# A change to a kernel

A Trainium2 kernel in Tile for eight cores. Each change is traced through the code before it is run; then its result is given, and at the end why.

## The reference

~~~python
import numpy as np
import jax
import jax.numpy as jnp
def _softmax(x, axis=-1):
    return jax.nn.softmax(x, axis=axis)
def _gelu(x):
    return jax.nn.gelu(x, approximate=True)
def _silu(x):
    return jax.nn.silu(x)
def _sigmoid(x):
    return jax.nn.sigmoid(x)
def _layernorm(x, axis=-1, eps=1e-5):
    m = jnp.mean(x, axis=axis, keepdims=True)
    v = jnp.var(x, axis=axis, keepdims=True)
    return (x - m) / jnp.sqrt(v + eps)
def _scatter_add(tgt, idx, src, axis=0):
    return tgt.at[idx].add(src)
def _segment_sum(src, seg, n):
    return jax.ops.segment_sum(src, seg, n)
kernel_name = 'mk_rec_standalone_d1_rec_40f637'
def setup_float32(seed: int = 0):
    np.random.seed(seed)
    _w = jnp.asarray
    def _rec_inputs():
        import jax
        import jax.numpy as jnp
        _rk = jax.random.key(0)
        r_x = 7.22013e-05 + 1.00017 * jax.random.normal(jax.random.fold_in(_rk, 1), (4096, 512), jnp.float32)
        return r_x
    r_x = _rec_inputs()
    def _L0_rec_setup():
        import jax, jax.numpy as jnp
        import numpy as np
        IN, H1, H2, H3, H4, OUT = (512, 2048, 2048, 1024, 512, 1)
        key = jax.random.key(0)
        ks = jax.random.split(key, 12)
        def lin(k, fan_in, fan_out):
            bound = 1.0 / np.sqrt(fan_in)
            k1, k2 = jax.random.split(k)
            W = jax.random.uniform(k1, (fan_out, fan_in), jnp.float32, -bound, bound)
            b = jax.random.uniform(k2, (fan_out,), jnp.float32, -bound, bound)
            return (W, b)
        x = jax.random.normal(ks[0], (16384, IN), jnp.float32)
        cross_w = jnp.ones((IN,), jnp.float32)
        cross_b = jnp.zeros((IN,), jnp.float32)
        W1, b1 = lin(ks[1], IN, H1)
        W2, b2 = lin(ks[2], H1, H2)
        W3, b3 = lin(ks[3], H2, H3)
        W4, b4 = lin(ks[4], H3, H4)
        Wo, bo = lin(ks[5], H4, OUT)
        return {'x': x, 'cross_w': cross_w, 'cross_b': cross_b, 'W1': W1, 'b1': b1, 'W2': W2, 'b2': b2, 'W3': W3, 'b3': b3, 'W4': W4, 'b4': b4, 'Wo': Wo, 'bo': bo}
    _L0_rec_all = _L0_rec_setup()
    _L0_rec_in = {k: v for k, v in _L0_rec_all.items() if k in ('cross_w', 'cross_b', 'W1', 'b1', 'W2', 'b2', 'W3', 'b3', 'W4', 'b4', 'Wo', 'bo', )}
    del _L0_rec_all
    return {
        "r_x": r_x,
        "L0_rec_cross_w": _L0_rec_in["cross_w"],
        "L0_rec_cross_b": _L0_rec_in["cross_b"],
        "L0_rec_W1": _L0_rec_in["W1"],
        "L0_rec_b1": _L0_rec_in["b1"],
        "L0_rec_W2": _L0_rec_in["W2"],
        "L0_rec_b2": _L0_rec_in["b2"],
        "L0_rec_W3": _L0_rec_in["W3"],
        "L0_rec_b3": _L0_rec_in["b3"],
        "L0_rec_W4": _L0_rec_in["W4"],
        "L0_rec_b4": _L0_rec_in["b4"],
        "L0_rec_Wo": _L0_rec_in["Wo"],
        "L0_rec_bo": _L0_rec_in["bo"],
    }
def reference_float32(r_x, L0_rec_cross_w, L0_rec_cross_b, L0_rec_W1, L0_rec_b1, L0_rec_W2, L0_rec_b2, L0_rec_W3, L0_rec_b3, L0_rec_W4, L0_rec_b4, L0_rec_Wo, L0_rec_bo):
    import jax
    import jax.numpy as jnp
    def _L0_rec_ref(x, cross_w, cross_b, W1, b1, W2, b2, W3, b3, W4, b4, Wo, bo):
        import jax, jax.numpy as jnp
        import numpy as np
        IN, H1, H2, H3, H4, OUT = (512, 2048, 2048, 1024, 512, 1)
        xw = x @ cross_w
        h = x * xw[:, None] + cross_b + x
        h = jax.nn.relu(h @ W1.T + b1)
        h = jax.nn.relu(h @ W2.T + b2)
        h = jax.nn.relu(h @ W3.T + b3)
        h = jax.nn.relu(h @ W4.T + b4)
        return h @ Wo.T + bo
    y = _L0_rec_ref(r_x, L0_rec_cross_w, L0_rec_cross_b, L0_rec_W1, L0_rec_b1, L0_rec_W2, L0_rec_b2, L0_rec_W3, L0_rec_b3, L0_rec_W4, L0_rec_b4, L0_rec_Wo, L0_rec_bo)
    return y
_drawn_inputs = setup_float32
def setup_float32(seed=0):
    import zlib
    import numpy as np
    out = dict(_drawn_inputs(seed))
    spreads = {'L0_rec_cross_w': (1.0, 0.2), 'L0_rec_cross_b': (0.0, 0.8)}
    factors = {'L0_rec_b1': 27.041, 'L0_rec_b2': 8.0, 'L0_rec_b3': 8.0, 'L0_rec_b4': 4.327}
    for name, (base, spread) in spreads.items():
        noise = np.random.default_rng([zlib.crc32(name.encode()), seed]).standard_normal(out[name].shape)
        drawn = base * np.exp(spread * noise) if base else spread * noise
        out[name] = jnp.asarray(drawn.astype(out[name].dtype))
    for name, factor in factors.items():
        out[name] = (out[name] * factor).astype(out[name].dtype)
    return out
def setup_inputs():
    return {k: jnp.asarray(v).astype(jnp.bfloat16) for k, v in setup_float32(0).items()}
def reference(**inputs):
    out = reference_float32(**{k: v.astype(jnp.float32) for k, v in inputs.items()})
    return jax.tree.map(lambda v: v.astype(jnp.bfloat16), out)
~~~

## The kernel

This version passes the check below. Lines that stand in the diff are not repeated here, as marked.

~~~python
from concourse import mybir
BF = mybir.dt.bfloat16
F32 = mybir.dt.float32
ACT = mybir.ActivationFunctionType
ALU = mybir.AluOpType
ET = mybir.EngineType
P = 128
T = 512
H = 256
def input_shard_spec():
    return {"r_x": (("core_a", "core_b", "hbm"), None)}
def kernel(tc, ins, outs):
    nc = tc.nc
    out = outs[0]
    x = ins["r_x"]
# ... lines 16 to 35 stand in the diff
        load_w1(0, 256)
        nc.sync.dma_start_transpose(out=xT[1][:], in_=x[H:T, :])
        load_w1(256, 256)
        load_w1(512, 256)
        load_w1(768, 256)
        load_w1(1024, 512)
        load_w1(1536, 512)
        raws = []
        for Wl, pairs in ((W2, 8), (W3, 4)):
            for i in range(pairs):
                t = rp.tile([P, 16, 2 * P], BF, name="raw", tag="raw")
                nc.sync.dma_start_transpose(out=t[:], in_=Wl[i * 256 : (i + 1) * 256, :])
                raws.append(t)
        w4 = rp.tile([P, 8, T], BF, name="w4", tag="raw")
        nc.sync.dma_start_transpose(out=w4[:], in_=W4[:, :])
        crow = cp.tile([8, P], BF, name="crow")
        nc.gpsimd.dma_start(out=crow[0:4, :], in_=ins["L0_rec_cross_w"][:].rearrange("(k p) -> k p", p=P))
        nc.gpsimd.dma_start(out=crow[4:8, :], in_=ins["L0_rec_cross_b"][:].rearrange("(k p) -> k p", p=P))
        ident = cp.tile([64, 64], BF, name="ident")
        nc.gpsimd.memset(ident[:], 1.0)
        nc.gpsimd.affine_select(
            out=ident[:], in_=ident[:], compare_op=ALU.is_equal, fill=0.0, base=0,
            pattern=[[-1, 64]], channel_multiplier=1,
        )
        prow = cp.tile([64, P], BF, name="prow")
        off = {}
        r = 0
        for n in ("b1", "b2", "b3", "b4", "Wo"):
            v = ins["L0_rec_" + n]
            src = v[:, :].flatten() if n == "Wo" else v[:]
            k = src.shape[0] // P
            nc.gpsimd.dma_start(out=prow[r : r + k, :], in_=src.rearrange("(k p) -> k p", p=P))
            off[n] = r
            r += k
        npar = r
        bo = cp.tile([1, 1], BF, name="bo")
        nc.gpsimd.dma_start(out=bo[:], in_=ins["L0_rec_bo"][:].unsqueeze(1))
        z = cp.tile([P, T], BF, name="z")
        nc.vector.memset(z[:], 0.0)
        warm = bank()
        for _ in range(6):
            nc.tensor.matmul(warm[:], lhsT=z[:, 0:P], rhs=z[:], start=True, stop=True)
        zf = cp.tile([P, 1], F32, name="zf")
        nc.scalar.activation(zf[:], z[:, 0:1], ACT.Relu)
        cps = bank(BF, 8)
        nc.tensor.transpose(cps[:], crow[:], ident[0:8, 0:8])
        cwb = cp.tile([P, 8], BF, name="cwb")
        nc.vector.tensor_copy(cwb[:], cps[:])
        cbb = cwb[:, 4:8]
# ... lines 85 to 92 stand in the diff
                nc.tensor.matmul(xw[:, 0:H], lhsT=cwb[:, k : k + 1].to_broadcast([P, P]), rhs=xT[s][:, k, :], start=k == 0, stop=k == 3)
            return xw
        def widen(s, xw):
# ... lines 96 to 102 stand in the diff
                else:
                    nc.gpsimd.tensor_scalar(
                        out=h0[s][:, k, :], in0=t[:], scalar1=cbf[:, k : k + 1], scalar2=None, op0=ALU.add
                    )
        par = cp.tile([P, 64], F32, name="par")
        parb = cp.tile([P, 64], BF, name="parb")
# ... lines 109 to 117 stand in the diff
            for m in (0, 1):
# ... lines 119 to 125 stand in the diff
            ps = bank(n=2)
            for m in (0, 1):
                for k in range(4):
                    nc.tensor.matmul(
                        ps[:, m : m + 1], lhsT=w1[m][:, k, :], rhs=cbb[:, k : k + 1], start=k == 0, stop=k == 3,
                        skip_group_check=True,
# ... lines 132 to 239 stand in the diff
        x1w = cross(1)
        p01 = l1(0, 1, xT)
# ... lines 242 to 286 stand in the diff
                nc.scalar.activation(o, i, ACT.Relu, bias=b)
            else:
                nc.vector.tensor_scalar(out=o, in0=i, scalar1=b, scalar2=0.0, op0=ALU.add, op1=ALU.max)
        wo = off["Wo"]
        one = cp.tile([P, P], BF, name="one")
        nc.gpsimd.memset(one[:], 0.0)
        nc.gpsimd.memset(one[:, 0:1], 1.0)
        wo3 = cp.tile([P, P], BF, name="wo3")
        nc.gpsimd.memset(wo3[:], 0.0)
# ... lines 296 to 325 stand in the diff
        h4 = [cp.tile([P, sl.stop - sl.start], BF, name="h4_%d" % i) for i, sl in enumerate(pieces)]
        def block3(i):
# ... lines 328 to 339 stand in the diff
        def out_z(i, first):
            sl = pieces[i]
            nc.tensor.matmul(
                py[i][:, 0 : sl.stop - sl.start], lhsT=one[:], rhs=z4[:, sl], start=first, stop=not first
            )
        def out_h(i, first):
            n = pieces[i].stop - pieces[i].start
            nc.tensor.matmul(py[i][:, 0:n], lhsT=wo3[:], rhs=h4[i][:], start=first, stop=not first)
        out_h(1, True)
        out_z(1, False)
        out_z(0, True)
        out_h(0, False)
        out_z(2, True)
        out_h(2, False)
        mine = cp.tile([1, T], BF, name="mine")
        for i in (1, 0, 2):
            sl = pieces[i]
            n = sl.stop - sl.start
            if i == 0:
                nc.scalar.activation(mine[:, sl], py[i][0:1, 0:n], ACT.Identity, bias=bof[:])
            else:
                nc.vector.tensor_scalar(out=mine[:, sl], in0=py[i][0:1, 0:n], scalar1=bof[:], scalar2=None, op0=ALU.add)
        every = cp.tile([1, 8, T], BF, name="every")
        with tc.collective(replica_groups=[list(range(8))], shared_outs=[every[:]], sems=1) as cc:
            (recv,) = cc.sems
            inc = cc.remote_dma_broadcast_einops(every[:], mine[:], remote_sem=recv, repeat="R p f -> S p R f")
            cc.wait_inc(recv, inc, acquire=[every[:]])
        nc.sync.dma_start(out=out[:, :].flatten().rearrange("(o t) -> o t", o=1), in_=every[:].rearrange("p r f -> p (r f)"))
~~~

## The check

Each version is built for the chip and then run in the instruction-level simulator with its race detector on. The run must end, and the outputs must be finite and agree with the reference within bounds. A version can fail by a data race, a semaphore race, a deadlock, NaN or inf, wrong values, a read of memory that it has not written, or a refusal by the build. The simulator fills memory that was never written with NaN and refuses most reads of bytes that still belong to an earlier tile. Tile gives a tile its slot at its first write; tiles of one tag take their slots in the order in which the code first writes them, while other ready work may be reordered; a deadlock over slots is found when the kernel is built. The race detector takes semaphore waits and drains, with what follows from them, as order. Queue order serves between TensorE's matmuls and transposes, except in the row-tile case below; on another engine it does not order a compute instruction's write after an earlier compute instruction's read, whatever the distance. It also counts as data races, when nothing orders them, two engines on one PSUM bank and 32-partition quadrant, reads included; two matmuls from different row tiles of one tiling mode into one bank and quadrant; and two Pool instructions in which different Q7 cores both read or both write the same 16 partitions, the cores being counted from each operand's start partition. A wait on an engine's compute instruction covers its earlier compute instructions. Most reads of SBUF or PSUM bytes last written under another tensor's name are refused, padding included.

## Change 1, to the kernel above

~~~diff
--- before.py
+++ after.py
@@ -16,20 +16,30 @@
     W1, W2, W3, W4 = [ins["L0_rec_W%d" % i] for i in (1, 2, 3, 4)]
     with (
         tc.sbuf_pool(name="const", bufs=1) as cp,
-        tc.sbuf_pool(name="raw", bufs=4) as rp,
+        tc.sbuf_pool(name="raw", bufs=6) as rp,
         tc.sbuf_pool(name="sums", bufs=2) as sp,
+        tc.sbuf_pool(name="first", bufs=4) as gp,
+        tc.sbuf_pool(name="left", bufs=1) as lp,
+        tc.sbuf_pool(name="right", bufs=2) as ip,
+        tc.sbuf_pool(name="small", bufs=1) as qp,
         tc.sbuf_pool(name="tmp", bufs=2) as tp,
         tc.sbuf_pool(name="scl", bufs=4) as hp,
+        tc.sbuf_pool(name="out", bufs=3) as yp,
         tc.psum_pool(name="ps", bufs=8) as pp,
         tc.manual_schedule(),
     ):
         def bank(dtype=F32, n=T, p=P):
             return pp.tile([p, n], dtype, name="ps", tag="ps")
-        xT = [cp.tile([P, 4, H], BF, name="xT%d" % s) for s in (0, 1)]
+        def four(t, o, n):
+            return t[:, o : o + 4 * n].rearrange("p (k n) -> p k n", k=4)
+        xh = ip.tile([P, 8 * T], BF, name="right12", tag="right12")
+        xT = [four(xh, s * 4 * H, H) for s in (0, 1)]
         w1 = []
+        wlow = rp.tile([P, 8 * T], BF, name="wlow", tag="raw")
+        whigh = rp.tile([P, 8 * T], BF, name="whigh", tag="raw")
         def load_w1(r, n):
-            t = cp.tile([P, 4, n], BF, name="w1_%d" % r)
-            nc.sync.dma_start_transpose(out=t[:], in_=W1[r : r + n, :])
+            t = four(whigh, 4 * (r - 1024), n) if n == T else four(wlow, 4 * r, n)
+            nc.sync.dma_start_transpose(out=t, in_=W1[r : r + n, :])
             for m in range(n // P):
                 w1.append(t[:, :, m * P : (m + 1) * P])
         nc.sync.dma_start_transpose(out=xT[0][:], in_=x[0:H, :])
@@ -85,8 +95,10 @@
         nc.tensor.matmul(warm[:, 0:H], lhsT=z[:, 0:P], rhs=z[:, 0:H], start=True, stop=True)
         cbf = cp.tile([P, 4], F32, name="cbf")
         nc.vector.tensor_copy(cbf[:], cps[:, 4:8])
-        xw1 = cp.tile([P, 2, H], F32, name="xw1")
-        h0 = [cp.tile([P, 4, H], BF, name="h0_%d" % s) for s in (0, 1)]
+        xl = ip.tile([P, 8 * T // 2], F32, name="right12", tag="right12")
+        xw1 = xl[:, 0:T].rearrange("p (s t) -> p s t", s=2)
+        l1t = xl[:, T : 3 * T]
+        h0 = [four(xh, (2 + s) * 4 * H, H) for s in (0, 1)]
         def cross(s):
             xw = bank()
             for k in range(4):
@@ -96,7 +108,7 @@
             nc.scalar.activation(xw1[:, s, :], xw[:, 0:H], ACT.Identity, bias=1.0)
         def scale(s, ks):
             for k in ks:
-                t = hp.tile([P, H], F32, name="h0t")
+                t = hp.tile([P, H], F32, name="h0t", tag="h0t")
                 nc.vector.tensor_tensor(out=t[:], in0=xw1[:, s, :], in1=xT[s][:, k, :], op=ALU.mult)
                 if k:
                     nc.scalar.activation(h0[s][:, k, :], t[:], ACT.Identity, bias=cbf[:, k : k + 1])
@@ -109,9 +121,8 @@
         def params():
             pt = bank(BF, 64)
             nc.tensor.transpose(pt[:, :npar], prow[:npar, :], ident[:npar, :npar])
-            nc.vector.tensor_copy(parb[:, :npar], pt[:, :npar])
             nc.vector.tensor_copy(par[:, :npar], pt[:, :npar])
-        h1 = cp.tile([P, 16, T], BF, name="h1")
+            return pt
         c1 = cp.tile([P, 2], F32, name="c1")
         def l1(j, s, rhs):
             ps = bank()
@@ -119,7 +130,7 @@
                 for k in range(4):
                     nc.tensor.matmul(
                         ps[:, m * H : (m + 1) * H], lhsT=w1[2 * j + m][:, k, :], rhs=rhs[s][:, k, :],
-                        start=k == 0, stop=k == 3, skip_group_check=True,
+                        start=m == k == 0, stop=k == 3, skip_group_check=True,
                     )
             return ps
         def l1_bias():
@@ -132,108 +143,253 @@
                     )
             return ps
         def l1_unscaled(ps, s):
-            t = cp.tile([P, 2, H], F32, name="l1t%d" % s)
+            t = l1t[:, s * T : (s + 1) * T].rearrange("p (m t) -> p m t", m=2)
             nc.vector.tensor_tensor(
-                out=t[:], in0=ps[:].rearrange("p (m t) -> p m t", m=2),
+                out=t, in0=ps[:].rearrange("p (m t) -> p m t", m=2),
                 in1=xw1[:, s : s + 1, :].to_broadcast([P, 2, H]), op=ALU.mult,
             )
             return t
+        def half(h, m, c):
+            return h[:, m // 2, 2 * c + m % 2, :]
         def l1_evac(src, j, s, bias):
             for m in (0, 1):
                 nc.scalar.activation(
-                    h1[:, 2 * j + m, s * H : (s + 1) * H], src[:, m * H : (m + 1) * H], ACT.Relu,
+                    half(h1, 2 * j + m, s), src[:, m * H : (m + 1) * H], ACT.Relu,
                     bias=bias[:, m : m + 1],
                 )
         def l1_b(j):
             b = off["b1"] + 2 * j
             return par[:, b : b + 2]
-        def dsum_a(h, j, d):
-            nc.vector.tensor_tensor(
-                out=d[:, 0, :], in0=h[:, 2 * j, H:T], in1=h[:, 2 * j + 1, H:T], op=ALU.subtract
-            )
-        def dsum_b(h, j, d):
-            b11, b21, b22 = h[:, 2 * j, 0:H], h[:, 2 * j + 1, 0:H], h[:, 2 * j + 1, H:T]
-            nc.vector.tensor_tensor(out=d[:, 2, :], in0=b11, in1=b22, op=ALU.add)
-            nc.vector.tensor_tensor(out=d[:, 1, :], in0=b21, in1=b11, op=ALU.subtract)
-            dsum_a(h, j, d)
-            nc.vector.tensor_tensor(
-                out=d[:, 3:5, :], in0=h[:, 2 * j : 2 * j + 2, 0:H], in1=h[:, 2 * j : 2 * j + 2, H:T], op=ALU.add
-            )
-        d1 = [cp.tile([P, 5, H], BF, name="d1_%d" % j) for j in range(8)]
-        d2 = [cp.tile([P, 5, H], BF, name="d2_%d" % j) for j in range(8)]
+        FORMS = (
+            (0, 0, 1, 1, ALU.add), (1, 0, 0, 0, ALU.subtract), (0, 0, 0, 1, ALU.add), (1, 0, 1, 1, ALU.add),
+            (0, 1, 1, 1, ALU.subtract),
+        )
+        class Right:
+            def __init__(self, h, d):
+                self.h, self.d = h, d
+                self.in12 = self.in5 = None
+            def t13(self, j):
+                nc.vector.tensor_tensor(
+                    out=self.d[:, j, 0:2, :], in0=self.h[:, j, 2:4, :], in1=self.h[:, j, 0:3:2, :], op=ALU.subtract
+                )
+            def t2(self, j):
+                nc.vector.tensor_tensor(
+                    out=self.d[:, j, 2, :], in0=self.h[:, j, 3, :], in1=self.d[:, j, 0, :], op=ALU.subtract
+                )
+            def t4(self, j):
+                nc.vector.tensor_tensor(
+                    out=self.d[:, j, 3, :], in0=self.h[:, j, 1, :], in1=self.d[:, j, 2, :], op=ALU.subtract
+                )
+            def tsum(self, j):
+                self.t13(j)
+                self.t2(j)
+                self.t4(j)
+            def inner12(self, k, lo, hi, eng):
+                if self.in12 is None:
+                    self.in12 = ip.tile([P, 8 * T], BF, name="right12", tag="right12")[:].rearrange(
+                        "p (x k n t) -> p x k n t", x=2, k=4, n=4
+                    )
+                h = self.h[:, 2 * k : 2 * k + 2, lo:hi, :].rearrange("p r x (c t) -> p x r c t", c=2)
+                self.four(self.in12[:, lo:hi, k], h, eng)
+            def inner5(self, k, eng):
+                if self.in5 is None:
+                    self.in5 = ip.tile([P, 4 * T], BF, name="right5", tag="right5")[:].rearrange(
+                        "p (k n t) -> p k n t", k=4, n=4
+                    )
+                d = self.d[:, 2 * k : 2 * k + 2, 0:1, :].rearrange("p r x (c t) -> p x r c t", c=2)
+                self.four(self.in5[:, k : k + 1], d, eng)
+            def four(self, o, b, eng):
+                eng.tensor_tensor(out=o[:, :, 0:2, :], in0=b[:, :, :, 1, :], in1=b[:, :, 0, :, :], op=ALU.subtract)
+                eng.tensor_tensor(out=o[:, :, 2, :], in0=b[:, :, 1, 1, :], in1=o[:, :, 0, :], op=ALU.subtract)
+                eng.tensor_tensor(out=o[:, :, 3, :], in0=b[:, :, 1, 0, :], in1=o[:, :, 2, :], op=ALU.subtract)
+        h1 = cp.tile([P, 8, 4, H], BF, name="h1")
+        da, db = [cp.tile([P, 8, 4, H], BF, name=n) for n in ("da", "db")]
+        R1 = Right(h1, da)
         class WSums:
             def __init__(self, t):
-                n = t.shape[1] // 2
-                self.t, self.n = t, n
-                self.s = sp.tile([P, 5, 8, P], BF, name="ws", tag="ws")
+                self.t, self.n = t, t.shape[1] // 2
+                self.s = {}
                 self.a = [[t[:, c::2, r * P : (r + 1) * P] for c in (0, 1)] for r in (0, 1)]
-            def pool(self):
-                a = self.a
-                nc.gpsimd.tensor_tensor(out=self.s[:, 4, : self.n], in0=a[0][1], in1=a[1][1], op=ALU.subtract)
-            def vec(self, n):
-                a = self.a
-                l, r, op = (
-                    (a[0][0], a[1][1], ALU.add),
-                    (a[1][0], a[0][0], ALU.subtract),
-                    (a[0][0], a[0][1], ALU.add),
-                    (a[1][0], a[1][1], ALU.add),
-                )[n]
-                nc.vector.tensor_tensor(out=self.s[:, n, : self.n], in0=l, in1=r, op=op)
-        def prod(n, ps, lhs, rhs, start, stop):
-            for k in range(n):
+            def sum(self, n, eng):
+                pool = gp if n == 1 else sp
+                self.s[n] = pool.tile([P, 8, P], BF, name="s%d" % n, tag="s%d" % n)
+                a, s = self.a, self.get
+                i0, i1, op = {
+                    1: lambda: (a[1][0], a[1][1], ALU.add), 2: lambda: (s(1), a[0][0], ALU.subtract),
+                    3: lambda: (a[0][0], a[1][0], ALU.subtract), 4: lambda: (a[0][1], s(2), ALU.subtract),
+                }[n]()
+                eng.tensor_tensor(out=s(n), in0=i0, in1=i1, op=op)
+            def get(self, n):
+                return self.s[n][:, : self.n, :]
+        class Left:
+            def __init__(self, wa, wb, kind, tag=None):
+                self.w, self.kind = (wa, wb), kind
+                self.x = x = 2 if kind == 12 else 1
+                tag = tag or ("left12" if kind == 12 else "left5")
+                self.s = lp.tile([P, 4 * x * T], BF, name=tag, tag=tag)[:].rearrange(
+                    "p (n k x m) -> p n k x m", n=4, k=4, x=x
+                )
+            def a(self, i, r):
+                w = self.w[i]
+                if self.kind == 5:
+                    return w.get(1)[:, r::2, :].unsqueeze(2)
+                return w.t[:, :, 0:P].rearrange("p (k r x) m -> p r k x m", r=2, x=2)[:, r, :, : self.x, :]
+            def sum(self, n, eng):
+                s, a = self.s, self.a
+                i0, i1, op = {
+                    1: lambda: (a(1, 0), a(1, 1), ALU.add), 2: lambda: (s[:, 0], a(0, 0), ALU.subtract),
+                    3: lambda: (a(0, 0), a(1, 0), ALU.subtract), 4: lambda: (a(0, 1), s[:, 1], ALU.subtract),
+                }[n]()
+                eng.tensor_tensor(out=s[:, n - 1], in0=i0, in1=i1, op=op)
+        COL, STEP, HOP = 0.000512, 0.068, 0.1
+        def cost(n):
+            return STEP + n * 0.00052
+        class Flow:
+            def __init__(self, ve):
+                self.pe, self.ve = 0.0, ve
+                self.jobs, self.outs, self.n = [], [], 0
+            def job(self, key, n, fn, at=0.0, prio=0, ops=1):
+                self.n += 1
+                self.jobs.append((prio, self.n, key, cost(n) + (ops - 1) * STEP, at, fn))
+                self.jobs.sort(key=lambda j: j[:2])
+            def run(self, j):
+                self.jobs.remove(j)
+                j[5]()
+                self.ve = max(self.ve, j[4]) + j[3]
+            def need(self, *keys):
+                for j in [j for j in self.jobs if j[2] in keys]:
+                    if j in self.jobs:
+                        self.run(j)
+            def fill(self, upto):
+                while self.jobs:
+                    ready = [j for j in self.jobs if j[4] <= self.ve]
+                    if not ready:
+                        at = min(j[4] for j in self.jobs)
+                        if at >= upto:
+                            return
+                        self.ve = at
+                        continue
+                    if self.ve + ready[0][3] > upto + SLACK:
+                        return
+                    self.run(ready[0])
+            def vec(self, r, n, out, in0, in1, op=ALU.add):
+                self.fill(r)
+                nc.vector.tensor_tensor(out=out, in0=in0, in1=in1, op=op)
+                self.ve = max(self.ve, r) + cost(n)
+            def copy(self, o, i, r=None):
+                r = max(r or 0.0, self.pe) + HOP
+                self.flush(r)
+                nc.scalar.copy(o, i)
+                return r + 0.3
+            def out(self, r, fn, then=None):
+                self.outs.append((r, fn, then))
+            def flush(self, r):
+                while self.outs and self.outs[0][0] <= r:
+                    t, fn, then = self.outs.pop(0)
+                    fn()
+                    if then:
+                        then(t + 0.5)
+        SLACK = 0.15
+        F = Flow(0.0)
+        def f32t(name):
+            return tp.tile([P, H], F32, name=name, tag=name)
+        def small(name):
+            return qp.tile([P, P], F32, name=name, tag=name)
+        def matmuls(ps, lhs, rhs, ks, n, start):
+            for k in ks:
                 nc.tensor.matmul(
-                    ps[:, 0:H], lhsT=lhs(k), rhs=rhs(k), start=start and k == 0, stop=stop and k == n - 1,
-                    skip_group_check=True,
-                )
-        def pair(ws, h, d, hn, i, b0, nxt, dn, late, stored=None):
-            t, s = ws.t, ws.s
-            lo, hi = 2 * i, 2 * i + 1
-            bl, bh = par[:, b0 + lo : b0 + lo + 1], par[:, b0 + hi : b0 + hi + 1]
-            def f32t(n):
-                return tp.tile([P, H], F32, name=n, tag=n)
-            if nxt:
-                nxt.pool()
-            pa, pb, pc = bank(), bank(), bank()
-            prod(ws.n, pb, lambda k: s[:, 3, k, :], lambda k: h[:, 2 * k, 0:H], True, True)
-            s2 = f32t("s2")
-            nc.scalar.copy(s2[:], pb[:, 0:H])
-            late()
-            if nxt:
-                nxt.vec(3)
-            prod(ws.n, pa, lambda k: s[:, 2, k, :], lambda k: h[:, 2 * k + 1, H:T], True, True)
-            s5 = f32t("s5")
-            nc.scalar.copy(s5[:], pa[:, 0:H])
-            q = f32t("q")
-            nc.vector.tensor_tensor(out=q[:], in0=s2[:], in1=s5[:], op=ALU.add)
-            if nxt:
-                nxt.vec(2)
-            prod(ws.n, pc, lambda k: s[:, 0, k, :], lambda k: d[k][:, 2, :], True, True)
-            v = f32t("v")
-            nc.vector.tensor_tensor(out=v[:], in0=pc[:, 0:H], in1=q[:], op=ALU.subtract)
-            if nxt:
-                nxt.vec(0)
-            prod(ws.n, pb, lambda k: t[:, 2 * k + 1, P : 2 * P], lambda k: d[k][:, 1, :], False, True)
-            nc.scalar.activation(hn[:, hi, 0:H], pb[:, 0:H], ACT.Relu, bias=bh)
-            if nxt:
-                nxt.vec(1)
-            prod(ws.n, pa, lambda k: t[:, 2 * k, 0:P], lambda k: d[k][:, 0, :], False, True)
-            nc.scalar.activation(hn[:, lo, H:T], pa[:, 0:H], ACT.Relu, bias=bl)
-            if stored:
-                stored(1, 0)
-                stored(0, 1)
-                block3(1)
-            prod(ws.n, pb, lambda k: s[:, 4, k, :], lambda k: d[k][:, 4, :], False, True)
-            u = f32t("u")
-            nc.vector.tensor_tensor(out=u[:], in0=v[:], in1=pb[:, 0:H], op=ALU.add)
-            nc.scalar.activation(hn[:, lo, 0:H], u[:], ACT.Relu, bias=bl)
-            prod(ws.n, pa, lambda k: s[:, 1, k, :], lambda k: d[k][:, 3, :], False, True)
-            y = f32t("y")
-            nc.vector.tensor_tensor(out=y[:], in0=v[:], in1=pa[:, 0:H], op=ALU.add)
-            nc.scalar.activation(hn[:, hi, H:T], y[:], ACT.Relu, bias=bh)
-            if stored:
-                stored(0, 0)
-                stored(1, 1)
-            return lambda: dn and dsum_b(hn, i, dn[i])
+                    ps, lhsT=lhs(k), rhs=rhs(k), start=start and k == 0, stop=k == n - 1, skip_group_check=True
+                )
+                F.pe += rhs(k).shape[-1] * COL
+        def inner(x, X, L, R, i):
+            al, ar, bl, br = [X[p][:, q * P : (q + 1) * P] for p in "ab" for q in (0, 1)]
+            lone = x == 2
+            S = lambda n: lambda k: L.s[:, n - 1, k, i, :]
+            A = lambda p, r: lambda k: L.a(p, r)[:, k, i, :]
+            src = R.d[:, :, 0, :] if x == 5 else R.h[:, :, x - 1, :]
+            B = lambda r, c: lambda k: src[:, 2 * k + r, c * P : (c + 1) * P]
+            D = lambda n: lambda k: (R.in5 if x == 5 else R.in12[:, x - 1])[:, k, {1: 0, 3: 1, 2: 2, 4: 3}[n], :]
+            f, u1, u2 = [small("%s%d" % (n, x)) for n in ("f", "u", "w")]
+            mul = lambda ps, lhs, rhs, start=False: matmuls(ps, lhs, rhs, range(4), 4, start)
+            mul(bl, A(0, 0), B(0, 0), lone)
+            if lone:
+                f1 = small("f0")
+                F.copy(f1[:], bl)
+            else:
+                F.copy(al, bl)
+            yield
+            mul(ar, S(1), D(1))
+            F.copy(f[:], ar)
+            yield
+            mul(bl, S(2), D(2))
+            F.copy(u1[:], bl)
+            yield
+            mul(al, A(0, 1), B(1, 0))
+            if lone:
+                F.vec(F.pe + HOP, P, al, f1[:], al)
+            yield
+            mul(ar, S(4), B(1, 1))
+            F.vec(F.pe + HOP, P, ar, u1[:], ar)
+            yield
+            mul(bl, S(3), D(3))
+            t = F.copy(u2[:], bl)
+            yield
+            mul(bl, A(1, 1), D(4))
+            F.vec(max(t, F.pe + HOP), P, br, u2[:], f[:])
+            yield
+        class Pair:
+            def __init__(self, key, ws, R, hn, i, b0, X):
+                self.key, self.ws, self.R, self.hn, self.i, self.X = key, ws, R, hn, i, X
+                self.lo, self.hi = 2 * i, 2 * i + 1
+                self.bl, self.bh = [par[:, b0 + m : b0 + m + 1] for m in (self.lo, self.hi)]
+                self.t = {}
+                self.at = {}
+                self.start2 = True
+            def mul(self, m, ps, start, ks=None):
+                ws, h, d, t = self.ws, self.R.h, self.R.d, self.ws.t
+                s = {3: 4, 5: 1, 6: 2, 7: 3}.get(m)
+                F.need((self.key, s))
+                lhs = {
+                    1: lambda k: t[:, 2 * k, 0:P], 2: lambda k: t[:, 2 * k + 1, 0:P],
+                    4: lambda k: t[:, 2 * k + 1, P : 2 * P],
+                }.get(m, lambda k: ws.get(s)[:, k, :])
+                rhs = {
+                    1: lambda k: h[:, k, 0, :], 2: lambda k: h[:, k, 1, :], 3: lambda k: h[:, k, 3, :],
+                    4: lambda k: d[:, k, 3, :], 5: lambda k: d[:, k, 0, :], 6: lambda k: d[:, k, 2, :],
+                    7: lambda k: d[:, k, 1, :],
+                }[m]
+                matmuls(ps, lhs, rhs, ks or range(ws.n), ws.n, start)
+            def out(self, r, c, src, t):
+                def fn():
+                    nc.scalar.activation(
+                        half(self.hn, self.hi if r else self.lo, c), src, ACT.Relu,
+                        bias=self.bh if r else self.bl,
+                    )
+                F.out(t, fn, lambda t: self.done(r, c, t))
+            def done(self, r, c, t):
+                pass
+            def hold(self, n):
+                self.t[n] = f32t("c%d" % n)
+                self.at[n] = F.copy(self.t[n][:], self.X[1 if n > 5 else n], None)
+            def add(self, r, c, n, src, t):
+                y = yp.tile([P, H], F32, name="y", tag="y")
+                F.vec(max(t, self.at[n]), H, y[:], self.t[n][:], src)
+                self.out(r, c, y[:], F.ve + HOP)
+            def step(self, m, part=None):
+                n = self.ws.n
+                ks = {None: range(n), 0: range(n // 2), 1: range(n // 2, n)}[part]
+                X = self.X[{1: 1, 5: 5, 2: 2, 6: 1, 3: 5, 7: 1, 4: 1}[m]]
+                self.mul(m, X, m in (1, 5) or m == 2 and self.start2, ks)
+                if part == 0:
+                    return
+                if m in (6, 7):
+                    self.hold(m)
+                if m == 3:
+                    self.add(0, 1, 6, X, F.pe + HOP)
+                if m == 7:
+                    self.add(1, 1, 7, self.t[5][:], 0.0)
+                if m == 4:
+                    self.out(1, 0, X, F.pe + HOP)
         x0w = cross(0)
         widen(0, x0w)
         p00 = l1(0, 0, xT)
@@ -242,45 +398,211 @@
         scale(0, (0, 1))
         widen(1, x1w)
         scale(0, (2, 3))
-        scale(1, range(4))
-        params()
+        scale(1, (0,))
+        pt = params()
+        scale(1, (1, 2, 3))
         pb1 = l1_bias()
         b = off["b1"]
         nc.vector.tensor_tensor(out=c1[:], in0=pb1[:], in1=par[:, b : b + 2], op=ALU.add)
+        nc.vector.tensor_copy(parb[:, :npar], pt[:, :npar])
+        J = 3
+        h2 = cp.tile([P, 8, 4, H], BF, name="h2")
+        scratch = h2[:].rearrange("p j n t -> p (j n) t")
+        lsum = scratch[:, 10:15, :].rearrange("p n (k m) -> p n k m", k=2)
+        rsum = scratch[:, 0:10, :].rearrange("p (a k) t -> p a k t", k=2)
+        la = [[w1[2 * J + r][:, c::2, :] for c in (0, 1)] for r in (0, 1)]
+        for n in (3, 2, 0, 4, 1):
+            f = FORMS[n]
+            nc.gpsimd.tensor_tensor(out=lsum[:, n], in0=la[f[0]][f[1]], in1=la[f[2]][f[3]], op=f[4])
+        def l1_rsums():
+            for o, s0, k0, s1, k1, op in ((0, 0, 0, 1, 1, ALU.add), (1, 0, 1, 0, 0, ALU.subtract), (2, 1, 0, 1, 1, ALU.subtract)):
+                nc.vector.tensor_tensor(out=rsum[:, o], in0=h0[s0][:, k0::2, :], in1=h0[s1][:, k1::2, :], op=op)
+            nc.vector.tensor_tensor(
+                out=scratch[:, 6:10, :], in0=h0[0][:], in1=h0[1][:], op=ALU.add
+            )
+        def l1_mul(n, ps, start):
+            lhs, rhs = {
+                1: (lsum[:, 0], rsum[:, 0]), 2: (lsum[:, 3], h0[0][:, 0::2, :]), 3: (la[0][0], rsum[:, 2]),
+                4: (la[1][1], rsum[:, 1]), 5: (lsum[:, 2], h0[1][:, 1::2, :]),
+                6: (lsum[:, 1], [rsum[:, 3, 0, :], rsum[:, 4, 0, :]]), 7: (lsum[:, 4], [rsum[:, 3, 1, :], rsum[:, 4, 1, :]]),
+            }[n]
+            for k in (0, 1):
+                nc.tensor.matmul(
+                    ps[:, 0:H], lhsT=lhs[:, k, :], rhs=rhs[k] if n > 5 else rhs[:, k, :],
+                    start=start and k == 0, stop=k == 1, skip_group_check=True,
+                )
+        def l1_out(r, c, src):
+            m = 2 * J + r
+            b = off["b1"] + m
+            nc.scalar.activation(half(h1, m, c), src, ACT.Relu, bias=par[:, b : b + 1])
         r0 = l1_unscaled(p00, 0)
-        l1_evac(r0[:].rearrange("p m t -> p (m t)"), 0, 0, c1)
         r1 = l1_unscaled(p01, 1)
         l1_evac(l1(1, 0, h0), 1, 0, l1_b(1))
-        l1_evac(r1[:].rearrange("p m t -> p (m t)"), 0, 1, c1)
+        l1_evac(r0.rearrange("p m t -> p (m t)"), 0, 0, c1)
         l1_evac(l1(2, 0, h0), 2, 0, l1_b(2))
-        dsum_b(h1, 0, d1[0])
-        l1_evac(l1(1, 1, h0), 1, 1, l1_b(1))
-        dsum_b(h1, 1, d1[1])
-        l1_evac(l1(2, 1, h0), 2, 1, l1_b(2))
-        dsum_b(h1, 2, d1[2])
-        ws = WSums(raws[0])
-        ws.pool()
-        for j in range(3, 8):
-            for half in (0, 1):
-                l1_evac(l1(j, half, h0), j, half, l1_b(j))
-            if j < 7:
-                dsum_b(h1, j, d1[j])
+        l1_evac(r1.rearrange("p m t -> p (m t)"), 0, 1, c1)
+        l1_rsums()
+        e1, e2 = l1(1, 1, h0), l1(2, 1, h0)
+        pb, pa, pc = bank(), bank(), bank()
+        c, q, v = [hp.tile([P, H], F32, name=n, tag="h0t")[:] for n in ("lc", "lq", "lv")]
+        l1_mul(2, pb, True)
+        l1_mul(5, pa, True)
+        l1_mul(1, pc, True)
+        nc.scalar.copy(c, pb[:, 0:H])
+        nc.vector.tensor_tensor(out=q, in0=c, in1=pa[:, 0:H], op=ALU.add)
+        nc.vector.tensor_tensor(out=v, in0=pc[:, 0:H], in1=q, op=ALU.subtract)
+        l1_evac(e1, 1, 1, l1_b(1))
+        l1_evac(e2, 2, 1, l1_b(2))
+        e = l1(4, 0, h0)
+        l1_mul(4, pb, False)
+        l1_mul(3, pa, False)
+        l1_out(1, 0, pb[:, 0:H])
+        l1_out(0, 1, pa[:, 0:H])
+        l1_evac(e, 4, 0, l1_b(4))
+        R1.tsum(0)
+        R1.tsum(1)
+        l1_evac(l1(4, 1, h0), 4, 1, l1_b(4))
+        l1_mul(7, pb, False)
+        l1_mul(6, pa, False)
+        for r, ps in ((0, pb), (1, pa)):
+            u = hp.tile([P, H], F32, name="lu", tag="h0t")
+            nc.vector.tensor_tensor(out=u[:], in0=v, in1=ps[:, 0:H], op=ALU.add)
+            l1_out(r, r, u[:])
+        R1.tsum(2)
+        R1.tsum(4)
+        R1.tsum(3)
+        W = [WSums(r) for r in raws] + [WSums(w4[:, :, 0 : 2 * P])]
+        first = Left(W[0], W[1], 1, "left5")
+        R1.inner12(0, 0, 1, nc.gpsimd)
+        R1.inner12(1, 0, 1, nc.gpsimd)
+        for j in range(5, 8):
+            for c in (0, 1):
+                l1_evac(l1(j, c, h0), j, c, l1_b(j))
+                if j == 7 and c == 0:
+                    R1.tsum(6)
             if j == 5:
-                ws.vec(3)
-                ws.vec(2)
-            if j > 5:
-                ws.vec(7 - j)
-        late = lambda: dsum_b(h1, 7, d1[7])
-        h2 = cp.tile([P, 16, T], BF, name="h2")
-        for i in range(8):
-            nxt = WSums(raws[i + 1])
-            late = pair(ws, h1, d1, h2, i, off["b2"], nxt, d2, late)
-            ws = nxt
-        h3 = cp.tile([P, 8, T], BF, name="h3")
-        for i in range(4):
-            nxt = WSums(raws[9 + i] if i < 3 else w4[:, :, 0 : 2 * P])
-            late = pair(ws, h2, d2, h3, i, off["b3"], nxt, d1, late)
-            ws = nxt
+                R1.tsum(j)
+                R1.inner12(2, 0, 1, nc.gpsimd)
+                W[0].sum(1, nc.vector)
+            if j == 6:
+                W[0].sum(2, nc.vector)
+        for n in (1, 3, 2, 4):
+            first.sum(n, nc.gpsimd)
+        R1.inner12(3, 0, 1, nc.vector)
+        R1.tsum(7)
+        R2, R3 = Right(h2, db), Right(h1[:, 0:4], da)
+        def wsum(w, n, prio=0, at=0.0):
+            if w < 13:
+                F.job((w, n), 1024 if w < 12 else 512, lambda: W[w].sum(n, nc.vector), max(at, F.pe), prio)
+        for w, n in ((1, 1), (0, 4), (0, 3), (1, 2), (1, 4), (1, 3), (2, 1), (3, 1)):
+            wsum(w, n, 0, 0.0 if w < 2 else 3.5 * (w - 1))
+        F.ve = 2.0
+        for k in range(4):
+            F.job(("i2", 0, k), 512, lambda k=k: R1.inner12(k, 1, 2, nc.vector), 0.0, 1, 3)
+            F.job(("i5", 0, k), 512, lambda k=k: R1.inner5(k, nc.vector), 0.0, 1, 3)
+        ORDER = {
+            0: "2a 2b 5a 1 5b0 1 5b1 1 1 c5a c5b 1 c1a 1 11a 1 c1b 6a 11b 6b 3a 3b 7a 7b 4a 4b",
+            4: "1 5 1 5 1 5 1 5 1 5 1 5 c1a c5a 1 5 2 6a0 2 6a1 2 3a0 2 3a1 c1b c5b 2 6b0 2 6b1 2 11a 11b 3b 7a 7b 4a 4b",
+        }
+        USUAL = "1 5 2 1 5 2 1 5 2 1 5 2 1 5 2 1 5 2 c1a c5a 1 5 2 11a 6a c1b c5b 6b 11b 3a 3b 7a 7b 4a 4b"
+        def banks():
+            x1, x5 = bank(), bank()
+            x2 = bank()
+            y5, y1 = bank(), bank()
+            lo, hi = slice(0, H), slice(H, T)
+            return {1: {"a": x1[:, lo], "b": y1[:, lo]}, 5: {"a": x5[:, lo], "b": y5[:, lo]}, 2: {"a": x2[:, lo], "b": x2[:, hi]}}
+        def clear(n, p):
+            q = P * (p == "a")
+            F.copy(nx[n][p][:, q : q + P], z[:, 0:P])
+        nx = banks()
+        clear(1, "a")
+        clear(1, "b")
+        L12 = L5 = None
+        for g in range(6):
+            R, Rn, base, bn = (R1, R2, 0, "b2") if g < 4 else (R2, R3, 8, "b3")
+            ws = 2 * g, 2 * g + 1
+            X = nx
+            pair = {
+                p: Pair(w, W[w], R, Rn.h, w - base, off[bn], {n: X[n][p] for n in X}) for p, w in zip("ab", ws)
+            }
+            pair["b"].start2 = False
+            def rights(q, Rn=Rn, last=g in (3, 5), deep=g < 4):
+                j = q.i
+                seen = []
+                pr = -1 if last else 1
+                def done(r, c, t):
+                    seen.append((r, c))
+                    if set(seen) >= {(0, 0), (0, 1), (1, 1)} and (r, c) != (1, 0):
+                        F.job(("t13", j), 512, lambda: Rn.t13(j), t, pr)
+                        F.job(("t2", j), 256, lambda: Rn.t2(j), t, pr)
+                        if deep and j % 2:
+                            F.job(("i5", 1, j // 2), 512, lambda: Rn.inner5(j // 2, nc.vector), t, pr, 3)
+                    if deep and j % 2 and last and c == 0:
+                        F.job(("i%d" % (1 + r), 1, j // 2), 512, lambda: Rn.inner12(j // 2, r, r + 1, nc.vector), t, pr, 3)
+                    elif deep and j % 2 and set(seen) >= {(0, 0), (1, 0)} and c == 0:
+                        F.job(("i12", 1, j // 2), 1024, lambda: Rn.inner12(j // 2, 0, 2, nc.vector), t, pr, 3)
+                    if len(seen) == 4:
+                        F.job(("t4", j), 256, lambda: Rn.t4(j), t, pr)
+                q.done = done
+            for q in pair.values():
+                rights(q)
+            chain = {}
+            if g == 0:
+                chain[1] = inner(1, X[1], first, R, 0)
+            else:
+                for x, L, i in ((1, L12, 0), (2, L12, 1), (5, L5, 0)):
+                    chain[x] = inner(x, X[x], L, R, i)
+            if g == 1:
+                F.need(*[(n, 0, k) for n in ("i2", "i5") for k in range(4)])
+            if g == 4:
+                F.flush(1e9)
+                F.need(
+                    *[(n, 1, k) for n in ("i1", "i2", "i12", "i5") for k in range(4)],
+                    *[(n, k) for n in ("t13", "t2", "t4") for k in range(8)]
+                )
+            if g < 5:
+                a, b = W[2 * g + 2], W[2 * g + 3]
+                n12, n5 = Left(a, b, 12), Left(a, b, 5)
+            def lefts5():
+                F.need((2 * g + 2, 1), (2 * g + 3, 1))
+                for n in (1, 3, 2, 4):
+                    n5.sum(n, nc.gpsimd)
+            if 0 < g < 5:
+                lefts5()
+            if g == 0:
+                for n in (1, 3, 2, 4):
+                    n12.sum(n, nc.gpsimd)
+            for w in (2 * g + 4, 2 * g + 5):
+                wsum(w, 1, 0, F.pe + 4.0 * (w - 2 * g - 3))
+            for o in ORDER.get(g, USUAL).split():
+                if len(o) == 1:
+                    next(chain[int(o)])
+                elif o[0] == "c":
+                    pair[o[2]].hold(int(o[1]))
+                elif o[:2] == "11":
+                    q = pair[o[2]]
+                    q.add(0, 0, 1, q.X[2], F.pe + HOP)
+                else:
+                    m, q = int(o[0]), pair[o[1]]
+                    q.step(m, int(o[2]) if len(o) > 2 else None)
+                    if o == "7b" and g < 5:
+                        nx = banks()
+                        for n, p in ((1, "a"), (5, "a"), (1, "b")):
+                            clear(n, p)
+                    if o == "4b" and g < 5:
+                        clear(5, "b")
+                    s = {6: 2, 3: 4, 7: 3}.get(m)
+                    if s and not o[2:] == "0":
+                        wsum(q.key + 2, s)
+                    if g == 0 and o == "6b":
+                        lefts5()
+            if 0 < g < 5:
+                for n in (1, 3, 2, 4):
+                    n12.sum(n, nc.gpsimd)
+            L12, L5 = n12, n5
+        F.flush(1e9)
+        F.fill(1e9)
+        h3 = R3.h
         def relu(o, i, m, eng):
             b = par[:, off["b4"] + m : off["b4"] + m + 1]
             if eng == 0:
@@ -296,30 +618,29 @@
         nc.gpsimd.tensor_copy(wo3[:, 0:1], parb[:, wo + 3 : wo + 4])
         bof = cp.tile([1, 1], F32, name="bof")
         nc.gpsimd.tensor_copy(bof[:], bo[:])
-        r4 = cp.tile([P, 3, T], F32, name="r4")
-        zz = [[cp.tile([P, H], F32, name="zz%d%d" % (j, i)) for i in (0, 1)] for j in (0, 1)]
+        r4 = ip.tile([P, 2 * T], F32, name="right5", tag="right5")[:].rearrange("p (j n t) -> p j n t", j=1, n=4)
+        r42 = lp.tile([P, 2 * T], F32, name="left5", tag="left5")
+        zz = [[hp.tile([P, H], F32, name="zz%d%d" % (j, i), tag="h0t") for i in (0, 1)] for j in (0, 1)]
         z4 = cp.tile([P, T], BF, name="z4")
         l4 = bank()
-        for k in (0, 1, 2, 3, 4, 5, 7, 6):
+        for k in range(8):
             nc.tensor.matmul(
-                l4[:], lhsT=w4[:, k, 2 * P : 3 * P], rhs=h3[:, k, :], start=k == 0, stop=k == 6
+                l4[:], lhsT=w4[:, k, 2 * P : 3 * P], rhs=h3[:, k // 2, k % 2 :: 2, :], start=k == 0, stop=k == 7
             )
-        def first():
-            late()
-            relu(r4[:, 2, :], l4[:], 2, 0)
-            for half in (0, 1):
+        def early():
+            relu(r42[:, 0:T], l4[:], 2, 0)
+            for c in (0, 1):
                 nc.vector.tensor_scalar(
-                    out=zz[0][half][:], in0=r4[:, 2, half * H : (half + 1) * H], scalar1=par[:, wo + 2 : wo + 3],
+                    out=zz[0][c][:], in0=r42[:, c * H : (c + 1) * H], scalar1=par[:, wo + 2 : wo + 3],
                     scalar2=None, op0=ALU.mult,
                 )
         seen = [0, 0]
-        def weigh(m, half):
-            sl = slice(half * H, (half + 1) * H)
-            n = seen[half]
-            seen[half] += 1
+        def weigh(m, c):
+            n = seen[c]
+            seen[c] += 1
             nc.vector.scalar_tensor_tensor(
-                out=z4[:, sl] if n else zz[1][half][:], in0=r4[:, m, sl], scalar=par[:, wo + m : wo + m + 1],
-                in1=zz[n][half][:], op0=ALU.mult, op1=ALU.add,
+                out=z4[:, c * H : (c + 1) * H] if n else zz[1][c][:], in0=half(r4, m, c),
+                scalar=par[:, wo + m : wo + m + 1], in1=zz[n][c][:], op0=ALU.mult, op1=ALU.add,
             )
         Q = H // 2
         pieces = [slice(0, H), slice(H, H + Q), slice(H + Q, T)]
@@ -328,12 +649,33 @@
             sl = pieces[i]
             n = sl.stop - sl.start
             ps = bank()
+            lo = sl.start % H
             for k in range(8):
                 nc.tensor.matmul(
-                    ps[:, 0:n], lhsT=w4[:, k, 3 * P : 4 * P], rhs=h3[:, k, sl], start=k == 0, stop=k == 7
+                    ps[:, 0:n], lhsT=w4[:, k, 3 * P : 4 * P], rhs=half(h3, k, sl.start // H)[:, lo : lo + n], start=k == 0, stop=k == 7
                 )
             relu(h4[i][:], ps[:, 0:n], 3, i // 2)
-        pair(ws, h3, d1, r4, 0, off["b4"], None, None, first, weigh)
+        early()
+        X = {n: bank()[:, 0:H] for n in (1, 5, 2)}
+        q = Pair(12, W[12], R3, r4, 0, off["b4"], X)
+        q.step(1)
+        q.hold(1)
+        q.step(5)
+        q.hold(5)
+        q.step(2)
+        q.add(0, 0, 1, X[2], 0.0)
+        q.step(6)
+        q.step(3)
+        F.flush(1e9)
+        weigh(0, 0)
+        q.step(7)
+        F.flush(1e9)
+        weigh(0, 1)
+        block3(1)
+        q.step(4)
+        F.flush(1e9)
+        weigh(1, 1)
+        weigh(1, 0)
         block3(0)
         block3(2)
         py = [bank() for _ in pieces]
~~~

### Trace

1. Inventory, in diff order.
- Pools: `raw` 4→6; new `first`, `left`, `right`, `small`, `out`. xT and h0 become views of `xh`, W1 of `wlow`/`whigh`, and xw1 and the l1 temporaries of `xl`.
- `l1` start flag becomes `m == k == 0`; `pt` is returned and `parb` is copied later.
- h layout becomes `[P, 8, 4, H]`, with `half(h, m, c)`; classes Right, Left, Flow, `inner` and Pair replace `pair`.
- One level-1 block (J=3) becomes Strassen, with scratch inside `h2`.
- A six-group loop over `ORDER`, with new banks and `clear`, replaces the layer-2/3 loops. The tail uses r4, r42 and zz in shared tags.

2. Views. `four(xh, s*1024, 256)` covers 0:2048 and h0 covers 2048:4096, which is 8*T. wlow: r=0,256,512,768 at 4r, n=256, ending at 4096. whigh: offsets 0 and 2048, each 2048 wide. xl is 2048 fp32: xw1 0:512, l1t 512:1536. All lie inside their tiles and disjoint.

3. Could `raw` slots deadlock? Fifteen tiles share six slots: wlow, whigh, raw0..raw11, w4. raw4 waits for wlow (last read by level 1), raw6 for raw0 (last read in g=0), w4 for raw6 (last read in g=3). raw6 is first wanted by the s1 jobs of g=1 and the Left of g=2, after g=0. No cycle.

4. `right12` has two slots: xh, xl, R1.in12, R2.in12. R1.in12 is first written on Pool before levels j=5..7 finish reading h0. xl is already finished with; even if xh's slot were wanted, Pool would wait for PE and ACT work that needs nothing from Pool. R2.in12 comes after both. `right5`: R1.in5, R2.in5, then r4 (2T fp32 = 4096 bytes, same as 4T bf16).

5. `left5` has one slot, yet for 0 < g < 5 `lefts5()` is emitted before chain 5 of the same group has read the current L5. Does Pool block something PE needs? Pool waits for chain 5; chain 5 needs only sums already issued; n12 sums come after `ORDER`. The wait resolves.

6. Level-1 Strassen. lsum holds A00+A11, A10−A00, A00+A01, A10+A11, A01−A11. rsum 0..2 are B00+B11, B10−B00, B01−B11; slots 6..9 hold h0[0]+h0[1] for k=0..3. n=6 reads slots 6 and 8 (k=0,2), n=7 slots 7 and 9. pb=M2+M4=C10, pa=M5+M3=C01, v=M1−M2−M5; v+pb+M7=C00 and v+pa+M6=C11. Correct. The four `h0t` slots hold lc, lq, lv, lu; the second lu reuses lc, already read.

7. Outer Winograd. With h index 2c+r, d0=B01−B00, d1=B11−B01, d2=B11−d0, d3=B10−d2. S1=A10+A11, S2=S1−A00, S3=A00−A10, S4=A01−S2. `add(0,0,1,X2)`=M1+M2; `add(0,1,6,X5)`=U2+M5+M3; `add(1,1,7,t5)`=U3+M5; X1 after m=4 is U3+A11·d3. All four blocks are right.

8. Inner Winograd: bl=P1, ar=P5, bl+=P6, al=P1+P2, ar+=P3 then +u1, bl+=P7 then P4, br=u2+f. Counts of "1", "5", "2" in `USUAL` and `ORDER[4]` are seven each, and seven "1" in `ORDER[0]`; each generator has seven yields. c1a follows the fifth step, where ar is final.

9. The sharp question: for x=1 and 5, `F.copy(al, bl)` seeds al from ACT, br is written by VectorE, and later matmuls have start=False. The Trainium skill's PSUM page says engine writes leave `has_written` alone, so a seed is added to only where the bit is already set. Which tenants leave columns 0:256 unset? cps and pt (bf16 transposes) and pb1 (two columns). Tenants in order: warm, cps, x0w, p00, x1w, p01, pt, pb1, then l1(1,0), l1(2,0), e1, e2, pb, pa, pc, and eight l1 banks. In turn, the last eight cover every slot with 512 columns set. Group banks keep 0:256 set: an x2 bank's start at bl clears bits, then bl, al and ar set H:H+P and 0:H. In g=0, direct 2a, 2b and 5a also set 0:256. So the seeds accumulate, given that slot turn; the printed lines do not show the allocator's choice, but each slot gets several full tenants.

10. Zeroing: the first non-start matmuls land on bl and ar; `clear` writes a's P:2P and b's 0:P with z. For lone x=2, start=True on bl clears the bank and al, ar overwrite, after which f1 is added. `br` is read only. The `l1` flag `m == k == 0` leaves columns H:T clear, so m=1, k=0 overwrites.

11. Bank supply: at 7b new x1, x5, y1 are taken while old x1, y1 still serve 4a/4b; old x2 and x5 are already read. Five old plus three new is eight; y5 and x2 follow. Fits.

12. `y` has three slots and its ACT readers are delayed in `F.outs`. Last stretch of `USUAL`: 11a, flushed by 6a's copy; 11b, 3a, 3b, then 7a's copy flushes all three before the fifth y. A wait never falls on a reader queued behind its own consequence.

13. Jobs: does s2 run before s1? (w,1) carries a lower number and, for w = 2 to 11, is forced by `lefts5` a group earlier; `mul` forces (key,s). t13, t2 and i5 are queued in order at one time; `F.need` at g=1 and g=4 plus the final flush/fill emit the rest. Every d and in12 byte is written before its matmul.

14. Legality: Pool operands are all SBUF. Each VectorE op with PSUM has one PSUM input (`al`, `ar`); br takes two SBUF inputs. All compute operands start at partition 0.

15. Space: h1, h2, da, db 64 KiB; raw 48; sums 12; first 8; left 12; right 24; small 5; tmp 8; scl 4; out 3: 188 KiB, or 192512 bytes. Constants (every 8192; z, z4, h4, mine 1024 each; the rest about 2 KB) near 14.1 KB. About 206.6 KB, under about 212,800.

16. Tail: l4 reads `h3[:, k//2, k%2::2, :]`, 2×256 columns in order c0, c1. r4 goes through `half(r4, m, c)` after each flush, before weigh. zz uses four `h0t` slots.

17. Weighing: no certain fault found. The riskiest new access is the seeded accumulation of step 9, closed by the eight full-width l1 tenants before `banks()`. Residual risk is bf16 rounding of chained sums and slot turn. A pass is forecast.

Verdict before the run: it passes the check (chance of passing: 73 in 100).

### Result

The version passed the check.

## Why change 1 passed

A near version gave wrong values:

~~~text
AssertionError: relative error 1.231981e+00 > 2e-2
assert 1.2319814154168807 < 0.02
~~~

From that version to this one (the hunks that bear on the fault; one other is left out):

~~~diff
--- before.py
+++ after.py
@@ -131,5 +131,5 @@
                     nc.tensor.matmul(
                         ps[:, m * H : (m + 1) * H], lhsT=w1[2 * j + m][:, k, :], rhs=rhs[s][:, k, :],
-                        start=k == 0, stop=k == 3, skip_group_check=True,
+                        start=m == k == 0, stop=k == 3, skip_group_check=True,
                     )
             return ps
@@ -303,5 +303,6 @@
                 F.pe += rhs(k).shape[-1] * COL
         def inner(x, X, L, R, i):
-            al, ar, bl, br = [X[:, q * P : (q + 1) * P] for q in range(4)]
+            al, ar, bl, br = [X[p][:, q * P : (q + 1) * P] for p in "ab" for q in (0, 1)]
+            lone = x == 2
             S = lambda n: lambda k: L.s[:, n - 1, k, i, :]
             A = lambda p, r: lambda k: L.a(p, r)[:, k, i, :]
@@ -311,8 +312,12 @@
             f, u1, u2 = [small("%s%d" % (n, x)) for n in ("f", "u", "w")]
             mul = lambda ps, lhs, rhs, start=False: matmuls(ps, lhs, rhs, range(4), 4, start)
-            mul(bl, A(0, 0), B(0, 0), True)
-            F.copy(al, bl)
+            mul(bl, A(0, 0), B(0, 0), lone)
+            if lone:
+                f1 = small("f0")
+                F.copy(f1[:], bl)
+            else:
+                F.copy(al, bl)
             yield
-            mul(ar, S(1), D(1), True)
+            mul(ar, S(1), D(1))
             F.copy(f[:], ar)
             yield
@@ -321,4 +326,6 @@
             yield
             mul(al, A(0, 1), B(1, 0))
+            if lone:
+                F.vec(F.pe + HOP, P, al, f1[:], al)
             yield
             mul(ar, S(4), B(1, 1))
@@ -338,5 +345,5 @@
                 self.t = {}
                 self.at = {}
-                self.left = 4
+                self.start2 = True
             def mul(self, m, ps, start, ks=None):
                 ws, h, d, t = self.ws, self.R.h, self.R.d, self.ws.t
@@ -373,5 +380,5 @@
                 ks = {None: range(n), 0: range(n // 2), 1: range(n // 2, n)}[part]
                 X = self.X[{1: 1, 5: 5, 2: 2, 6: 1, 3: 5, 7: 1, 4: 1}[m]]
-                self.mul(m, X, m in (1, 2, 5), ks)
+                self.mul(m, X, m in (1, 5) or m == 2 and self.start2, ks)
                 if part == 0:
                     return
@@ -495,17 +502,29 @@
             F.job(("i5", 0, k), 512, lambda k=k: R1.inner5(k, nc.vector), 0.0, 1, 3)
         ORDER = {
-            0: "2a 2b 5a 1 5b0 1 5b1 1 1 c5a 1 1 c1a 1 6a 11a c5b c1b 3a 7a 6b 11b 4a 3b 7b 4b",
-            4: "1 5 1 5 1 5 1 5 1 5 1 5 c1a c5a 1 5 2 6a0 2 6a1 2 3a0 2 3a1 2 7a0 2 7a1 2 11a c1b c5b 6b 11b 4a 3b 7b 4b",
+            0: "2a 2b 5a 1 5b0 1 5b1 1 1 c5a c5b 1 c1a 1 11a 1 c1b 6a 11b 6b 3a 3b 7a 7b 4a 4b",
+            4: "1 5 1 5 1 5 1 5 1 5 1 5 c1a c5a 1 5 2 6a0 2 6a1 2 3a0 2 3a1 c1b c5b 2 6b0 2 6b1 2 11a 11b 3b 7a 7b 4a 4b",
         }
-        USUAL = "1 5 2 1 5 2 1 5 2 1 5 2 1 5 2 1 5 2 c1a c5a 1 5 2 11a 6a 3a 7a c1b c5b 6b 11b 4a 3b 7b 4b"
+        USUAL = "1 5 2 1 5 2 1 5 2 1 5 2 1 5 2 1 5 2 c1a c5a 1 5 2 11a 6a c1b c5b 6b 11b 3a 3b 7a 7b 4a 4b"
+        def banks():
+            x1, x5 = bank(), bank()
+            x2 = bank()
+            y5, y1 = bank(), bank()
+            lo, hi = slice(0, H), slice(H, T)
+            return {1: {"a": x1[:, lo], "b": y1[:, lo]}, 5: {"a": x5[:, lo], "b": y5[:, lo]}, 2: {"a": x2[:, lo], "b": x2[:, hi]}}
+        def clear(n, p):
+            q = P * (p == "a")
+            F.copy(nx[n][p][:, q : q + P], z[:, 0:P])
+        nx = banks()
+        clear(1, "a")
+        clear(1, "b")
         L12 = L5 = None
         for g in range(6):
             R, Rn, base, bn = (R1, R2, 0, "b2") if g < 4 else (R2, R3, 8, "b3")
-            X = {n: bank() for n in (1, 5, 2)}
             ws = 2 * g, 2 * g + 1
+            X = nx
             pair = {
-                p: Pair(w, W[w], R, Rn.h, w - base, off[bn], {n: X[n][:, i * H : (i + 1) * H] for n in X})
-                for i, (p, w) in enumerate(zip("ab", ws))
+                p: Pair(w, W[w], R, Rn.h, w - base, off[bn], {n: X[n][p] for n in X}) for p, w in zip("ab", ws)
             }
+            pair["b"].start2 = False
             def rights(q, Rn=Rn, last=g in (3, 5), deep=g < 4):
                 j = q.i
@@ -567,4 +586,10 @@
                     m, q = int(o[0]), pair[o[1]]
                     q.step(m, int(o[2]) if len(o) > 2 else None)
+                    if o == "7b" and g < 5:
+                        nx = banks()
+                        for n, p in ((1, "a"), (5, "a"), (1, "b")):
+                            clear(n, p)
+                    if o == "4b" and g < 5:
+                        clear(5, "b")
                     s = {6: 2, 3: 4, 7: 3}.get(m)
                     if s and not o[2:] == "0":
~~~

The riskiest place is Winograd sums held in PSUM: `F.copy(al, bl)` seeds a block from ScalarE, and later matmuls run with start false. The deciding rule is a skill page's: a starting matmul clears the `has_written` bits of the whole 2 KiB bank on the 32-partition quadrants that it writes, ScalarE and VectorE writes do not change bits, and a non-starting matmul adds only where the bit is set.

The passing code obeys it. `start=m == k == 0` clears once per `l1` bank, so all 512 columns end set. `banks()` gives a and b separate banks for products 1 and 5. `mul(bl, A(0, 0), B(0, 0), lone)` starts only for x=2, where `f1` is added afterwards. `clear` zeroes `ar` and `bl`, whose old bits are set. `start2 = False` spares the shared `x2` bank.

The near version had all four blocks in one bank, with `mul(bl, ..., True)` and `mul(ar, S(1), D(1), True)`. The first start cleared the bits of `al` and the second those of `bl`, so `S(2)` overwrote P1 instead of adding to it, and the product into `al` overwrote its seed. In group 0, `5b0` cleared the bits over a's M5 in the shared bank, so `3a` overwrote M5 instead of adding to it. Relative error 1.231981 fits such lost terms. The message names no matmul, so which loss dominates is not shown.

The trace in hindsight. The forecast was right, and steps 9 and 10 decided it: they name the bit rule, the seeds and the zeroed blocks. Step 9 has two false remarks. The first is "each slot gets several full tenants". Taken in turn, the slots of `x1w`, `pb`, of `pt`, `pc` and of `pb1` get only one 512-column `l1` tenant each before `banks()`. The conclusion stands, because that last tenant sets columns 0:256. The second is that `2b` sets 0:256: it writes `x2[:, hi]`, columns 256:512, while `2a` sets 0:256 of that bank and `5b0` sets 0:256 of `y5`. Step 10's "`br` is read only" holds only for x=2, after VectorE has written `br`; for x=1 and 5 later matmuls add to it. Step 9's slot turn rests on a guess about the allocator, and step 12's flush on the code's own time estimates. The pass settles for the simulator that neither broke the result, and that the early `lefts5()` of step 5 builds. The chip was not run.

To carry over. When partial sums share a PSUM bank or are seeded by ScalarE or VectorE, list every start flag in that bank and check that the bits of each block added to later are still set.
